# A change to a kernel

A Trainium2 kernel in raw Bass. Each change is traced through the code before it is run; then its result is given, and at the end why.

## The inputs

From the reference program:

~~~python
kernel_name = 'mk_macaron_d1_jaxref_r4_9a4957'
~~~

The reference program's inputs, by name, type and shape:

~~~text
L0_attn_x: float32 [4, 1024, 256]
L0_attn_ln_w: float32 [256]
L0_attn_ln_b: float32 [256]
L0_attn_W_in: float32 [256, 1120]
L0_attn_conv_w: float32 [4, 1, 544]
L0_attn_conv_b: float32 [544]
L0_attn_A_log: float32 [64]
L0_attn_Dp: float32 [64]
L0_attn_dt_bias: float32 [64]
L0_attn_rms_w: float32 [512]
L0_attn_W_out: float32 [512, 256]
L0_ffn_router_w: float32 [8, 256]
L0_ffn_w1: float32 [8, 256, 512]
L0_ffn_w2: float32 [8, 512, 256]
~~~

## The kernel

This version passes the check below. Parts that the changes do not touch are left out, as marked.

~~~python
import math
from contextlib import ExitStack
import concourse.bass as bass
from concourse import mybir
F32, F16, U8 = mybir.dt.float32, mybir.dt.float16, mybir.dt.uint8
U32, I32 = mybir.dt.uint32, mybir.dt.int32
ALU = mybir.AluOpType
ACT = mybir.ActivationFunctionType
AX = mybir.AxisListType
ds = bass.ds
P = 128
B, T, D = 4, 1024, 256
E, HID = 8, 512
QT = P // B
NT = B * T // P
KD, KH = D // P, HID // P
CAP = B * T + P
# ... lines 18 to 23 left out
DI, DS_, DC, NH = 512, 16, 4, 64
HP = DI // NH
NB = DI // P
# ... lines 27 to 30 left out
ROW = 2 * D + 6
# ... lines 32 to 40 left out
C_W = [P, P, QT, E, E, NS, NS, 2 * (NT + 1)]
C_OFF = [sum(C_W[:i]) for i in range(len(C_W) + 1)]
V_LNW, V_LNB, V_CW, V_CB, V_RMS, V_DTB, V_DP, V_AL = range(8)
V_W = [KD, KD, (NB + 1) * DC, NB + 1, NB, NH, NB, NH]
# ... lines 45 to 50 left out
    def __init__(self, eng, sem, per_tile, before=0):
        self.eng, self.sem, self.per, self.before = eng, sem, per_tile, before
# ... lines 53 to 60 left out
def build(nc, a, out):
    with ExitStack() as ctx:
        def sb(name, shape, dt=F32):
            return ctx.enter_context(nc.sbuf_tensor(name, shape, dt))
        def sem(name):
            return ctx.enter_context(nc.semaphore(name))
        banks = [ctx.enter_context(nc.psum_tensor(f"bank{i}", [P, 512], F32)) for i in range(6)]
        two_banks = ctx.enter_context(nc.psum_tensor("bank67", [P, 1024], F32))
        banks += [two_banks[:, 0:512], two_banks[:, 512:1024]]
        across = two_banks[:, 256:768]
# ... lines 71 to 73 left out
        X = sb("X", [P, NT * D])
# ... lines 75 to 86 left out
        turned_y = nc.dram_tensor("turned_y", (2 * P, DI), F32, kind="Internal").ap()
        ychosen = nc.dram_tensor("ychosen", (2 * NT * P + 2 * P * NS, D), F32, kind="Internal").ap()
        arena = sb("arena", [P, ARENA])
        used = [0]
        def carve(cols, dt=F32, rows=P):
            n = cols * (1 if dt != F16 else 0) or cols // 2
            at, used[0] = used[0], used[0] + n
            assert used[0] <= ARENA, used[0]
            v = arena[0:rows, at:at + n]
            return v if dt == F32 else v.bitcast(dt)
        past = carve(NS * E)
        used[0] = 0
        xh = [carve(2 * D) for p in range(4)]
        drow32 = [carve(GT_ * ROW // 2) for p in range(2)]
        drow = [t.bitcast(F16) for t in drow32]
        xT = [carve(2 * D) for p in range(2)]
# ... lines 103 to 132 left out
        xTh = [carve(4 * P, F16) for p in range(XIN)]
        xtail = [carve(ROW - 2 * D, F16) for p in range(XIN)]
        hr = [carve(HID) for p in range(2)]
        hq = [carve(HID) for p in range(2)]
        hh = [carve(HID, F16) for p in range(HB)]
        hl = [carve(HID, F16) for p in range(HB)]
        ysb = [carve(D) for p in range(YB)]
        used[0] = route_end
        stage = [carve(1024) for p in range(NSTAGE)]
        used[0] = 0
        yl = [carve(2 * D) for p in range(NYL)]
        yg = [sb(f"yg{p}", [P, 2 * D]) for p in range(2)]
        st = sb("st", [P, 6 * GT_])
        used[0] = 0
        R = carve(NH * QT)
        bd = carve(NH * B * HP)
# ... lines 149 to 154 stand in the diff
        wdt = sb("wdt", [P, KD * NH])
        wo = sb("wo", [P, NB * D])
        vec = sb("vec", [P, V_OFF[-1]])
        negA = sb("negA", [P, NH])
        xn = sb("xn", [P, D])
        xnT = [sb(f"xnT{p}", [P, D]) for p in range(2)]
        U = [sb(f"U{p}", [P, (NB + 1) * B * (QT + DC - 1)]) for p in range(2)]
        cv = [sb(f"cv{p}", [P, (NB + 1) * P]) for p in range(2)]
        th = sb("th", [P, (NB + 1) * P])
        bm = sb("bm", [B * DS_, P])
        cm = [sb(f"cm{p}", [2 * B * DS_, P]) for p in range(2)]
        bt = [sb(f"bt{p}", [P, B * DS_]) for p in range(2)]
        cb = [sb(f"cb{p}", [P, QT]) for p in range(2)]
        one = sb("one", [1, P])
        dtx = [sb(f"dtx{p}", [P, DI]) for p in range(2)]
        v_ = sb("v_", [P, NH])
        vabs = sb("vabs", [P, NH])
        e_ = sb("e_", [P, NH])
        q_ = sb("q_", [P, NH])
        a_ = sb("a_", [P, NH])
        dt_ = [sb(f"dt{p}", [P, NH]) for p in range(2)]
        a16 = [sb(f"a16{p}", [P, 2 * NH], F16) for p in range(2)]
        ee = sb("ee", [P, 2 * NH + NH // 2])
        Hs = sb("Hs", [2 * B * DS_, DI // 2])
# ... lines 179 to 185 stand in the diff
        ma = sb("ma", [P, 6 + 2 + 2 + 2 + 2])
        mss = sb("mss", [P, 3])
        s = {}
        def S(name):
            if name not in s:
                s[name] = sem(name)
            return s[name]
        def hold(eng, name):
            eng.sem_inc(S(f"held_{name}"), 1)
        def Xk(k):
            return X[:, ds(k * D, D)] if not isinstance(k, int) else X[:, k * D:(k + 1) * D]
        def tail(t):
            return t[:, 2 * D:ROW].bitcast(F32)
        def row(t, k, n):
            return t[:, ds(k * n, n)]
        xv = a["x"].rearrange("b (k t) d -> k b t d", t=QT)
        ov = out.rearrange("b (k t) d -> k b t d", t=QT)
        NCHUNK = E
        def sync_load(sp):
# ... lines 205 to 207 left out
            for g in range(NG):
                for b in range(B):
                    sp.dma_start(X[b * QT:(b + 1) * QT, g * GT_ * D:(g + 1) * GT_ * D].rearrange("t (k d) -> t k d", d=D),
                                 a["x"][b].rearrange("(k t) d -> t k d", t=QT)[:, g * GT_:(g + 1) * GT_, :])\
# ... lines 212 to 226 left out
        def split_high(act, k):
            n, hi, lo, raw = weight_part(k)
            act.wait_ge(S(f"stage_in{n % NSTAGE}"), 16 * (n // NSTAGE + 1))
            act.activation(hi, raw, ACT.Copy, scale=WSCALE).then_inc(S("high_done"), 1)
        def split_low(dve, k):
            n, hi, lo, raw = weight_part(k)
            dve.wait_ge(S("high_done"), k + 1)
            m = dve.scalar_tensor_tensor(out=lo, in0=raw, scalar=WSCALE, in1=hi, op0=ALU.mult, op1=ALU.subtract)
# ... lines 235 to 237 left out
        def route_dve(dve, r):
# ... lines 239 to 245 left out
            def stats(g):
                cs.at(g)
                if r == 0:
                    dve.wait_ge(S(f"x_in{g}"), 16 * B)
# ... lines 250 to 259 left out
                dve.tensor_scalar(row(var, g, GT_), v, EPS, None, ALU.add).then_inc(S("var"), 1)
            def norm(g):
                dve.wait_ge(S("rstd"), g0 + g + 1)
                for h in range(2):
# ... lines 264 to 267 left out
                    for x in range(2):
                        k = g * GT_ + 2 * h + x
                        m = dve.tensor_scalar(xh[q % 4][:, x * D:(x + 1) * D], Xk(k), row(mv, k, 2)[:, 0:1], row(rstd, k, 1),
                                              ALU.subtract, ALU.mult)
                    m.then_inc(S("xh"), 1)
            def low(g):
                d = drow[g % 2].rearrange("p (j c) -> p j c", c=ROW)
                for h in range(2):
                    q = 2 * g0 + pair(g, h)
                    dve.wait_ge(S("hi"), q + 1)
                    dve.tensor_tensor(d[:, 2 * h:2 * h + 2, D:2 * D], xh[q % 4].rearrange("p (j c) -> p j c", c=D),
                                      d[:, 2 * h:2 * h + 2, 0:D], ALU.subtract).then_inc(S("lo"), 1)
# ... lines 280 to 282 left out
            def choose(g):
# ... lines 284 to 298 left out
                cc.link(dve.tensor_tensor(ohb[g % 2][:, :].rearrange("p (j e) -> p j e", e=E), oh4[:, :, 0], oh4[:, :, 1],
                                          ALU.add))
                cc.done()
                dve.sem_inc(S("ohb"), 1)
            def place_rows(g):
# ... lines 304 to 307 left out
                cr.link(dve.tensor_tensor(rk4, banks[4 + p][:, 0:GT_ * E].rearrange("p (j e) -> p j e", e=E),
                                          counted[p][:, :].unsqueeze(1).to_broadcast([P, GT_, E]), ALU.add))
                dve.tensor_tensor(counted[1 - p][:, :], counted[p][:, :], banks[4 + p][:, GT_ * E:(GT_ + 1) * E], ALU.add)\
                    .then_inc(S("counted"), 1)
                for x in range(2):
                    m = dve.tensor_tensor(pr4[:, :, x], oh4[:, :, x], rk4, ALU.mult)
                cr.link(m)
                cr.link(dve.tensor_reduce(slotf[:, :], prod[:, :].rearrange("p (c e) -> p c e", e=E), AX.X, ALU.add))
                if g + g0 >= 2:
                    dve.wait_ge(S(f"scat_{p}"), 16 * 2 * GT_ * (g // 2) + r * RUN["scat"])
                first = drow32[p].rearrange("p (j c) -> p j c", c=ROW // 2)[:, :, D + 2]
# ... lines 319 to 321 left out
            def weights_of(g):
# ... lines 323 to 326 left out
                cw.link(dve.tensor_scalar(den[:, :], ed[p][:, :], 1.0, 2.0 * WSCALE, ALU.add, ALU.mult))
                cw.link(dve.reciprocal(wt[:, :, 0], den[:, :]))
                dve.tensor_tensor(wt[:, :, 1], wt[:, :, 0], ed[p][:, :], ALU.mult).then_inc(S("wts"), 1)
# ... lines 330 to 352 left out
            c2.link(dve.tensor_scalar(ntf[:, 0:E], cnt[:, :], float(P - 1), None, ALU.add))
# ... lines 354 to 357 left out
            for e in range(1, E):
                c2.link(dve.tensor_tensor(cum[:, e:e + 1], cum[:, e - 1:e], ntf[:, e:e + 1], ALU.add))
            c2.link(dve.tensor_scalar(skip[:, :], ntf[:, 0:E], -1.0, float(CAP // P), ALU.mult, ALU.add))
# ... lines 361 to 363 left out
            c2.link(dve.tensor_reduce(tabf[:, 0:NS], pv[:, :, 0:E - 1], AX.X, ALU.add))
            c2.link(dve.tensor_tensor(pv, pv, skip[:, :].unsqueeze(1).to_broadcast([P, NS, E]), ALU.mult))
            c2.link(dve.tensor_reduce(tabf[:, NS:2 * NS], pv, AX.X, ALU.add))
            c2.link(dve.tensor_tensor(tabf[:, NS:2 * NS], const(C_TAB), tabf[:, NS:2 * NS], ALU.add))
            units = tabf[0:1, NS:2 * NS].rearrange("o (w two) -> o w two", two=2)
            c2.link(dve.scalar_tensor_tensor(out=tabi[:, :], in0=units[:, :, 1], scalar=float(TWO), in1=units[:, :, 0],
                                             op0=ALU.mult, op1=ALU.add))
            c2.link(dve.tensor_tensor(octf[:, 0:NS], tabf[0:1, 0:NS], cst[0:1, C_OFF[C_OCT]:C_OFF[C_OCT] + NS], ALU.mult))
            c2.link(dve.tensor_reduce(octf[:, NS:], octf[:, 0:NS].rearrange("o (w j) -> o w j", j=PACK), AX.X, ALU.add))
# ... lines 373 to 375 left out
        def route_act(act, r):
            g0 = r * NG
            def turned_rows(g):
                for h in range(2):
# ... lines 380 to 383 left out
                    act.activation(xT[h][:, :], banks[h][:, :], ACT.Copy).then_inc(S("xt"), 1)
            def rows(g):
# ... lines 386 to 389 left out
                for h in range(2):
                    q = 2 * g0 + pair(g, h)
                    act.wait_ge(S("xh"), q + 1)
                    act.activation(d[:, 2 * h:2 * h + 2, 0:D], xh[q % 4].rearrange("p (j c) -> p j c", c=D), ACT.Copy)\
                        .then_inc(S("hi"), 1)
                tk = const(C_TOK).rearrange("p (k two) -> p k two", two=2)[:, g * GT_:(g + 1) * GT_]
                act.activation(drow32[p].rearrange("p (j c) -> p j c", c=ROW // 2)[:, :, D:D + 2], tk, ACT.Copy)\
# ... lines 397 to 490 left out
        def pads(eng, r, experts):
            eng.wait_ge(S("zrow_set"), 2)
            eng.wait_ge(S("pad"), 1 + r * RUN["pad"])
            for e in experts:
                at = eng.value_load(padi[0:1, e:e + 1], min_val=0, max_val=(E - 1) * CAP + B * T)
                eng.dma_start(disp[ds(at, P), :], zrow[:, :]).then_inc(S("padded"), 16)
        def experts_sync(sp, r):
# ... lines 498 to 507 left out
            for t in range(NS):
# ... lines 509 to 518 left out
                sp.dma_start(xTh[t % XIN].rearrange("p (c t) -> p c t", t=P), disp[ds(at, P), 0:2 * D], transpose=True)\
                    .then_inc(S(f"xin_{t % XIN}"), 16)
                sp.dma_start(xtail[t % XIN], disp[ds(at, P), 2 * D:ROW]).then_inc(S(f"xtail_{t % XIN}"), 16)
# ... lines 522 to 528 left out
        def experts_pe(pe, r):
# ... lines 530 to 563 left out
            def down(t):
# ... lines 565 to 568 left out
                o = banks[4 + t % 2][:, 0:D]
                where = places(t, [2 * ((2 + i) * WN + c * D) for c in range(KH) for i in range(2)], AT)
                for c in range(KH):
                    hi, lo = hh[t % HB][:, c * P:(c + 1) * P], hl[t % HB][:, c * P:(c + 1) * P]
                    for n_, (x, w) in enumerate(((hi, "h"), (hi, "l"), (lo, "h"))):
                        mm = pe.matmul(o, x, chunk(where, 2 * ((2 + "hl".index(w)) * WN + c * D), D),
# ... lines 575 to 583 left out
        def experts_act(act, r):
# ... lines 585 to 596 left out
            def yout(t):
# ... lines 598 to 601 left out
                act.activation(ysb[t % YB][:, :], banks[4 + t % 2][:, 0:D], ACT.Copy).then_inc(S("ysb"), 1)
# ... lines 603 to 607 left out
        def experts_dve(dve, r):
            def take(t):
# ... lines 610 to 614 left out
                dve.tensor_scalar(place[t % 2][:, :], x[:, 2:3], tabf[:, t:t + 1], x[:, 0:1],
                                  ALU.not_equal, ALU.add).then_inc(S("place"), 1)
                dve.wait_ge(S("place"), n + 1)
                dve.scalar_tensor_tensor(out=didx[:, t % NIDX:t % NIDX + 1], in0=x[:, 1:2], scalar=float(2 * P * t),
                                         in1=place[t % 2][:, :], op0=ALU.mult, op1=ALU.add).then_inc(S("didx"), 1)
            def low(t):
# ... lines 621 to 624 left out
                dve.tensor_tensor(hq[t % 2][:, :], hr[t % 2][:, :], hr[t % 2][:, :], ALU.mult).then_inc(S("hq"), 1)
# ... lines 626 to 644 left out
        def combine_dve(dve, r):
            for k in range(NT):
                y = yl[k % NYL]
                dve.wait_ge(S(f"yl_{k % NYL}"), 16 * (k // NYL + 1))
                dve.scalar_tensor_tensor(out=Xk(k), in0=y[:, 0:D], scalar=row(wts, 2 * k, 1), in1=Xk(k),
                                         op0=ALU.mult, op1=ALU.add).then_inc(S("xhalf"), 1)
                dve.wait_ge(S("xhalf"), k + 1)
                dve.scalar_tensor_tensor(out=Xk(k), in0=y[:, D:2 * D], scalar=row(wts, 2 * k + 1, 1), in1=Xk(k),
                                         op0=ALU.mult, op1=ALU.add).then_inc(S("yl_used"), 1)
        def vc(i, j=0, n=None):
            return vec[:, V_OFF[i] + j:V_OFF[i] + j + (n or V_W[i])]
        def heads(ap, n):
            return ap.unsqueeze(2).to_broadcast([ap.shape[0], NH, n])
        def by_head(ap):
            return ap.rearrange("p (h e) -> p h e", h=NH)
        def taps(p, lo, n):
            return U[p][:, :].rearrange("p (j b t) -> p j b t", b=B, t=QT + DC - 1)[:, :, :, lo:lo + n]
# ... lines 662 to 666 left out
        def after(eng, name, count):
            if count > 0:
                eng.wait_ge(S(name), count)
        def inside(k):
            return 0 <= k < NT
        NTAP = (DC - 1) * (NB + 1)
        TG = QT // 4
        FIRST, LAST = -5, NT + 1
        v_ps = banks[0][:, 2 * P:2 * P + NH]
        sums_ps = banks[0][:, 2 * P + NH:2 * P + 3 * NH + NH // 2]
        cb_ps, bt_ps = banks[2][:, P:P + QT], banks[2][:, P + QT:P + QT + B * DS_]
        def by_heads(g):
# ... lines 679 to 685 stand in the diff
                dve.tensor_scalar(wo[:, j * D:(j + 1) * D], wo[:, j * D:(j + 1) * D], vc(V_RMS, j, 1), None, ALU.mult)\
# ... lines 687 to 693 stand in the diff
            ca = Chain(dve, S("m_chain_a"), 2)
            cb_ = Chain(dve, S("m_chain_b"), len(LOG1P) + 3)
            def stats(k):
                ca.at(k)
                dve.wait_ge(S("m_xsum"), 32 * (k + 1))
                ca.link(dve.bn_stats(ma[:, 0:6], Xk(k)))
                hold(dve, "dve")
                ca.link(dve.bn_aggr(ma[:, 6:8], ma[:, 0:6]))
                ca.done()
                dve.tensor_scalar(ma[:, 8:9], ma[:, 7:8], EPS, None, ALU.add)
                dve.tensor_scalar(ma[:, 9:10], ma[:, 7:8], 1.0 + EPS, EPS * EPS, ALU.mult, ALU.add).then_inc(S("m_va"), 1)
            def norm(k):
                dve.wait_ge(S("m_ra"), k + 1)
                after(dve, "m_xm", k)
                dve.tensor_scalar(xn[:, :], Xk(k), ma[:, 6:7], ma[:, 11:12], ALU.subtract, ALU.mult).then_inc(S("m_xn"), 1)
                dve.tensor_scalar(ma[:, 12:13], ma[:, 10:11], 1.0, None, ALU.add).then_inc(S("m_shift"), 1)
                dve.scalar_tensor_tensor(out=ma[:, 13:14], in0=ma[:, 6:7], scalar=-1.0, in1=ma[:, 10:11],
                                         op0=ALU.mult, op1=ALU.mult).then_inc(S("m_shift"), 1)
            def steps(k):
# ... lines 713 to 715 left out
                cb_.link(dve.tensor_scalar(q_[:, :], e_[:, :], LOG1P[-1], None, ALU.mult))
                for c in LOG1P[-2::-1]:
                    cb_.link(dve.scalar_tensor_tensor(out=q_[:, :], in0=q_[:, :], scalar=c, in1=e_[:, :], op0=ALU.add, op1=ALU.mult))
                cb_.link(dve.scalar_tensor_tensor(out=dt_[p][:, :], in0=v_[:, :], scalar=0.0, in1=q_[:, :], op0=ALU.max, op1=ALU.add))
                cb_.link(dve.scalar_tensor_tensor(out=a_[:, :], in0=dt_[p][:, :], scalar=DOWN, in1=negA[:, :],
                                                  op0=ALU.mult, op1=ALU.mult))
                cb_.link(dve.tensor_scalar(a_[:, :], a_[:, :], CLAMP * DOWN, ASCALE / DOWN, ALU.max, ALU.mult))
                high, rest = a16[p][:, 0:NH], a16[p][:, NH:2 * NH]
# ... lines 724 to 727 left out
            def conv(k):
                p = k % 2
                dve.wait_ge(S("m_U"), k + 1)
                dve.wait_ge(S("m_Ub"), k + 1)
                for c in range(DC - 1):
                    for j in range(NB + 1):
                        o = cv[p][:, j * P:(j + 1) * P].rearrange("p (b t) -> p b t", t=QT)
                        if c:
                            dve.wait_ge(S("m_tap"), k * NTAP + ((c - 1) * (NB + 1) + j + 1))
                        dve.scalar_tensor_tensor(out=o, in0=taps(p, c, QT)[:, j], scalar=vc(V_CW, j * DC + c, 1), in1=o,
                                                 op0=ALU.mult, op1=ALU.add).then_inc(S("m_tap"), 1)
            def silu(k):
                p = k % 2
                dve.wait_ge(S("m_th"), k + 1)
                dve.scalar_tensor_tensor(out=th[:, :], in0=th[:, :], scalar=1.0, in1=cv[p][:, :],
                                         op0=ALU.add, op1=ALU.mult).then_inc(S("m_si"), 1)
            def masked(k):
                n = B * DS_
                dve.wait_ge(S("m_si"), k + 1)
                dve.tensor_tensor(bm[:, :], th[0:n, NB * P:], const(C_HALF)[0:n, :], ALU.mult).then_inc(S("m_g"), 1)
                dve.tensor_tensor(cm[k % 2][0:n, :], th[n:2 * n, NB * P:], const(C_HALF)[n:2 * n, :], ALU.mult)\
                    .then_inc(S("m_g"), 1)
            def pairs(k):
                dve.wait_ge(S("m_cbp"), k + 1)
                dve.tensor_tensor(cb[k % 2][:, :], cb_ps, const(C_QM), ALU.mult).then_inc(S("m_cb"), 1)
            def stepped(k):
                p = k % 2
                dve.wait_ge(S("m_xsp"), k + 1)
                dve.tensor_tensor(by_head(dtx[p][:, :]), by_head(banks[4][:, :]), heads(dt_[p][:, :], HP), ALU.mult)\
                    .then_inc(S("m_dtx"), 1)
            def gate_in(k):
                dve.wait_ge(S("m_tz"), k + 1)
# ... lines 760 to 789 stand in the diff
                u = by_heads(g)
                dve.tensor_tensor(u, u, cb[k % 2][:, g * TG:(g + 1) * TG].unsqueeze(1).to_broadcast([P, NH, TG]), ALU.mult)\
                    .then_inc(S("m_M"), 1)
            def gate(k):
                p = k % 2
                dve.wait_ge(S("m_sum"), 16 * (k + 1))
                dve.wait_ge(S("m_gz"), k + 1)
                dve.tensor_tensor(G[:, :], yi[p][:, :], gz[p][:, :], ALU.mult).then_inc(S("m_G"), 1)
            for i in range(FIRST, LAST):
# ... lines 799 to 805 stand in the diff
                if inside(i):
                    decays(i, 0)
# ... lines 808 to 814 stand in the diff
                if inside(i):
                    decays(i, 2)
                    decays(i, 3)
                if inside(i + 1):
                    conv(i + 1)
                if inside(i):
                    gate_in(i)
                if inside(i + 1):
                    silu(i + 1)
                    masked(i + 1)
                if inside(i + 2):
                    steps(i + 2)
                if inside(i + 1):
                    pairs(i + 1)
                    stepped(i + 1)
# ... lines 830 to 837 stand in the diff
                pool.tensor_tensor(ma[:, 10:12], ma[:, 8:10], mhalf[:, 0:2], ALU.pow).then_inc(S("m_ra"), 1)
            def rms(k):
                pool.wait_ge(S("m_ss"), k + 1)
                hold(pool, "pool")
                pool.tensor_scalar(mss[:, 1:2], mss[:, 0:1], 1.0 / DI, 4.0 * EPS, ALU.mult, ALU.add)\
                    .then_inc(S("m_ms"), 1)
                pool.wait_ge(S("m_ms"), k + 1)
                after(pool, "m_x", k)
                hold(pool, "pool")
                pool.tensor_tensor(mss[:, 2:3], mss[:, 1:2], mhalf[:, 0:1], ALU.pow).then_inc(S("m_rr"), 1)
            def add_out(k):
# ... lines 849 to 883 stand in the diff
                    sp.dma_start(bd[b * QT:(b + 1) * QT, b * DI:(b + 1) * DI], dtx[k % 2][b * QT:(b + 1) * QT, :])\
                        .then_inc(S("m_bd"), 16)
            def move(k):
                p = k % 2
                whole = turned_y[p * P:(p + 1) * P, :]
                after(sp, "m_sum", 16 * (k - 1))
                sp.wait_ge(S("m_y1"), k + 1)
                for j in range(4):
                    sp.dma_start(whole.rearrange("(b t) (j c) -> j t b c", b=B, j=4)[j],
                                 y1[j * QT:(j + 1) * QT, :].rearrange("t (b c) -> t b c", b=B)).then_inc(S("m_yw"), 16)
            all_stored(sp, 0)
            sp.dma_start(upto[:, :], a["upto"]).then_inc(S("m_upto"), 16)
            for i in range(FIRST, LAST):
                if inside(i):
                    move(i)
                if inside(i + 5):
                    load(i + 5)
                if inside(i + 1):
# ... lines 902 to 908 stand in the diff
                act.wait_ge(S(f"yg_{p}"), 16 * (k // 2 + 1))
                for j in range(2):
                    act.activation(yg[p][:, j * D:(j + 1) * D], yg[p][:, j * D:(j + 1) * D], ACT.Identity,
                                   scale=row(wts, 2 * k + j, 1)).then_inc(S("m_yg"), 1)
            def sums(k):
                act.wait_ge(S("m_ep"), k + 1)
                after(act, "m_Hd", k)
                act.activation(ee[:, :], sums_ps, ACT.Exp, scale=1.0 / ASCALE).then_inc(S("m_ee"), 1)
            def decays(k, g):
                act.wait_ge(S("m_Lp"), 4 * k + g + 1)
                if g == 0:
                    after(act, "m_intra", k)
                act.activation(by_heads(g), banks[5 - g % 2][:, :].rearrange("p (t h) -> p h t", h=NH), ACT.Exp, scale=1.0 / ASCALE)\
                    .then_inc(S("m_L"), 1)
            def squares(k):
                act.wait_ge(S("m_G"), k + 1)
                act.activation(tz[:, :], G[:, :], ACT.Square, accum_out=mss[:, 0:1]).then_inc(S("m_ss"), 1)
            def turned_gate(k):
                act.wait_ge(S("m_GTp"), k + 1)
                after(act, "m_o", k)
                act.activation(GT[:, :], banks[1][:, :], ACT.Copy).then_inc(S("m_GT"), 1)
            def gate_in(k):
                act.wait_ge(S("m_z"), k + 1)
                after(act, "m_ss", k)
                after(act, "m_gz", k)
# ... lines 934 to 937 left out
            def normed(k):
                act.wait_ge(S("m_xT"), k + 1)
                after(act, "m_z", k - 1)
# ... lines 941 to 944 left out
            def out_of_heads(k):
                after(act, "m_yw", 64 * k)
                act.wait_ge(S("m_intra"), k + 1)
                act.activation(y1[:, :].rearrange("t (b r e) -> t r b e", b=B, e=HP),
                               banks[6][:, :].rearrange("t (r b e) -> t r b e", b=B, e=HP), ACT.Copy).then_inc(S("m_y1"), 1)
            def tanh_conv(k):
                act.wait_ge(S("m_tap"), (k + 1) * NTAP)
                after(act, "m_xsp", k)
                after(act, "m_xdp", k)
                after(act, "m_g", 2 * k)
                act.activation(th[:, :], cv[k % 2][:, :], ACT.Tanh, scale=0.5).then_inc(S("m_th"), 1)
            def steps(k):
                act.wait_ge(S("m_dtp"), k + 1)
                after(act, "m_a", 2 * k)
                act.activation(vabs[:, :], v_ps, ACT.Abs).then_inc(S("m_abs"), 1)
                act.activation(v_[:, :], v_ps, ACT.Copy).then_inc(S("m_v"), 1)
                act.wait_ge(S("m_abs"), k + 1)
# ... lines 962 to 968 stand in the diff
                act.wait_ge(S("m_bcp"), k + 1)
                after(act, "m_g", 2 * (k - 1))
                act.activation(cv[p][:, NB * P:], banks[2][:, 0:P], ACT.Identity, scale=vc(V_CW, NB * DC + DC - 1, 1),
                               bias=vc(V_CB, NB, 1))
                act.activation(taps(p, DC - 1, QT)[:, NB], banks[2][:, 0:P].rearrange("p (b t) -> p b t", t=QT),
                               ACT.Copy).then_inc(S("m_Ub"), 1)
            def channels(k):
                p = k % 2
                act.wait_ge(S("m_up"), k + 1)
                after(act, "m_g", 2 * (k - 1))
                after(act, "m_tap", (k - 1) * NTAP)
                for j in range(NB):
                    act.activation(cv[p][:, j * P:(j + 1) * P], banks[1][:, j * P:(j + 1) * P], ACT.Identity,
                                   scale=vc(V_CW, j * DC + DC - 1, 1), bias=vc(V_CB, j, 1))
                act.activation(taps(p, DC - 1, QT)[:, 0:NB], banks[1][:, :].rearrange("p (j b t) -> p j b t", b=B, t=QT),
                               ACT.Copy).then_inc(S("m_U"), 1)
            def spread_c(k):
                act.wait_ge(S("m_g"), 2 * (k + 1))
                after(act, "m_inter", k - 1)
                n = B * DS_
                act.activation(cm[k % 2][n:2 * n, :], cm[k % 2][0:n, :], ACT.Copy).then_inc(S("m_cm"), 1)
            def finish(k):
                act.wait_ge(S("m_o"), k + 1)
# ... lines 992 to 997 stand in the diff
                act.activation(bt[k % 2][:, :], bt_ps, ACT.Copy).then_inc(S("m_bt"), 1)
# ... lines 999 to 1009 stand in the diff
                    squares(i - 1)
                    turned_gate(i - 1)
                if inside(i):
                    gate_in(i)
                if inside(i + 2):
                    shifted(i + 2)
                    normed(i + 2)
# ... lines 1017 to 1022 left out
                    channels_bc(i + 2)
                if inside(i - 1):
                    finish(i - 1)
                if inside(i + 2):
                    channels(i + 2)
                if inside(i + 1):
                    spread_c(i + 1)
                    turned_b(i + 1)
# ... lines 1031 to 1038 stand in the diff
                    ww = w[:, c * n + lo:c * n + lo + (n if tokens_first else P)]
                    m = pe.matmul(o, x if tokens_first else ww, ww if tokens_first else x, start=c == 0,
                                  stop=last and c == KD - 1)
                return m
            def sums(k):
                p = k % 2
                pe.wait_ge(S("m_a"), 2 * (k + 1))
                after(pe, "m_ee", k)
                if inside(k + 1):
                    pe.wait_ge(S("m_v"), k + 2)
                for r in range(2):
                    rows = slice(r * B * DS_, (r + 1) * B * DS_)
                    for n in range(2):
                        part = a16[p][:, n * NH + r * NH // 2:n * NH + (r + 1) * NH // 2]
                        pe.matmul(sums_ps[rows, 2 * NH:], chunk16[:, rows], part, start=n == 0, stop=n == 1)
                for i, mask in enumerate((upto16, past16)):
                    for n in range(2):
# ... lines 1056 to 1062 stand in the diff
                    rows = slice(r * B * DS_, (r + 1) * B * DS_)
                    m = pe.matmul(across[:, r * DI // 2:(r + 1) * DI // 2], cm[k % 2][rows, :], Hs[rows, :], start=True, stop=True)
                m.then_inc(S("m_inter"), 1)
            def decays(k, g):
                p = k % 2
                if g == 0:
                    after(pe, "m_x", k - 1)
# ... lines 1070 to 1073 left out
                for t in range(g * TG, (g + 1) * TG):
                    o = banks[5 - g % 2][:, (t - g * TG) * NH:(t - g * TG + 1) * NH]
                    for n in range(2):
                        m = pe.matmul(o, upto[:, t * P:(t + 1) * P], a16[p][:, n * NH:(n + 1) * NH], start=n == 0, stop=n == 1)
                m.then_inc(S("m_Lp"), 1)
            def state(k):
                pe.wait_ge(S("m_yi"), k + 1)
                pe.wait_ge(S("m_dtxw"), k + 1)
                pe.wait_ge(S("m_bt"), k + 1)
                for r in range(2):
                    m = pe.matmul(banks[7][r * B * DS_:(r + 1) * B * DS_, 0:DI // 2], bt[k % 2][:, :],
                                  dtxw[:, r * DI // 2:(r + 1) * DI // 2], start=True, stop=True)
                m.then_inc(S("m_sp"), 1)
            def gate_in(k):
                pe.wait_ge(S("m_yd"), k + 1)
                proj(banks[3][:, :], wz, DI, 0, k % 2, True).then_inc(S("m_z"), 1)
            def turned_gate(k):
                pe.wait_ge(S("m_G"), k + 1)
                if inside(k + 2):
                    pe.wait_ge(S("m_U"), k + 3)
                for j in range(NB):
                    m = pe.transpose(banks[1][:, j * P:(j + 1) * P], G[:, j * P:(j + 1) * P], ident)
                m.then_inc(S("m_GTp"), 1)
            def project_out(k):
# ... lines 1098 to 1100 left out
                for j in range(NB):
                    m = pe.matmul(banks[5][:, 0:D], GT[:, j * P:(j + 1) * P], wo[:, j * D:(j + 1) * D],
                                  start=j == 0, stop=j == NB - 1)
                m.then_inc(S("m_o"), 1)
            def turned_norm(k):
                pe.wait_ge(S("m_xn"), k + 1)
                after(pe, "m_ee", k - 1)
# ... lines 1108 to 1110 left out
            def project_steps(k):
                pe.wait_ge(S("m_xnT"), k + 1)
                after(pe, "m_v", k)
                proj(v_ps, wdt, NH, 0, k % 2, True, last=False)
                pe.matmul(v_ps, one[:, :], vc(V_DTB)[0:1, :], start=False, stop=True).then_inc(S("m_dtp"), 1)
            def project_bc(k):
                pe.wait_ge(S("m_xnT"), k + 1)
                after(pe, "m_Ub", k)
                after(pe, "m_cb", k - 1)
                after(pe, "m_bt", k - 1)
                proj(banks[2][:, 0:P], wbc, P, 0, k % 2, False).then_inc(S("m_bcp"), 1)
            def project_in(k):
                pe.wait_ge(S("m_xnT"), k + 1)
                after(pe, "m_U", k)
                after(pe, "m_GT", k - 2)
                for j in range(NB):
                    m = proj(banks[1][:, j * P:(j + 1) * P], wx, DI, j * P, k % 2, False)
                m.then_inc(S("m_up"), 1)
            def intra(k):
                pe.wait_ge(S("m_bd"), 16 * B * (k + 1))
                after(pe, "m_y1", k)
                pe.wait_ge(S("m_yi"), k + 1)
                pe.wait_ge(S("m_M"), 4 * (k + 1))
                by_t = R[:, :].rearrange("p (h t) -> p h t", t=QT)
                by_b = bd[:, :].rearrange("p (b h e) -> p h b e", b=B, e=HP)
                for r in range(NH // 4):
                    for j in range(4):
                        h = j * (NH // 4) + r
                        m = pe.matmul(banks[6][j * QT:(j + 1) * QT, r * B * HP:(r + 1) * B * HP], by_t[:, h], by_b[:, h],
                                      start=True, stop=True)
                m.then_inc(S("m_intra"), 1)
            def turned_channels(k):
                pe.wait_ge(S("m_si"), k + 1)
                after(pe, "m_L", 4 * k)
                for j in range(NB):
                    m = pe.transpose(banks[4][:, j * P:(j + 1) * P], th[:, j * P:(j + 1) * P], ident)
                m.then_inc(S("m_xsp"), 1)
            def pairs(k):
                n = B * DS_
                pe.wait_ge(S("m_g"), 2 * (k + 1))
                after(pe, "m_cb", k)
                after(pe, "m_bt", k)
                if inside(k + 1):
                    pe.wait_ge(S("m_Ub"), k + 2)
                for b in range(B):
                    pe.matmul(cb_ps, bm[:, :], cm[k % 2][0:n, b * QT:(b + 1) * QT], start=b == 0, stop=b == B - 1)
                pe.transpose(bt_ps, bm[:, :], ident[0:n, 0:n]).then_inc(S("m_cbp"), 1)
            def skipped(k):
                after(pe, "m_gz", k)
                for j in range(NB):
                    m = pe.matmul(banks[3][:, j * P:(j + 1) * P], th[:, j * P:(j + 1) * P], diagD[:, j * P:(j + 1) * P],
                                  start=True, stop=True)
                m.then_inc(S("m_xdp"), 1)
            pe.wait_ge(S("m_upto"), 16)
            for i in range(FIRST, LAST):
                if inside(i):
# ... lines 1167 to 1170 left out
                    state(i)
# ... lines 1172 to 1185 left out
                if inside(i + 1):
                    turned_channels(i + 1)
                    pairs(i + 1)
                    skipped(i + 1)
        def store_out(act):
            n = 4
            for g in range(NT // n):
                act.wait_ge(S("yl_used"), n * (g + 1))
                for b in range(B):
                    act.dma_start(out[b].rearrange("(k t) d -> t k d", t=QT)[:, g * n:(g + 1) * n, :],
                                  X[b * QT:(b + 1) * QT, g * n * D:(g + 1) * n * D].rearrange("t (k d) -> t k d", d=D))\
                        .then_inc(S("stored"), 16)
            act.wait_ge(S("stored"), 16 * B * (NT // n))
# ... lines 1199 to 1237 left out
def constants():
# ... lines 1239 to 1241 left out
    same = p // QT == q // QT
    parts = {
        C_ID: p == q,
        C_HALF: np.where(p < B * DS_, 0.25, 0.5) * (p % (B * DS_) // DS_ == q // QT),
        C_QM: p % QT <= np.arange(QT)[None, :],
# ... lines 1247 to 1254 left out
    c16 = np.concatenate([p == q, p < q, np.ones((P, P), bool), same & (p <= q), same & (p > q),
                          p // QT == q % (B * DS_) // DS_], axis=1).astype(np.float16)
    s_, t = np.arange(P)[None, None, :], np.arange(QT)[None, :, None]
    r_ = np.arange(P)[:, None, None]
    upto = (r_ // QT == s_ // QT) & (r_ > s_) & (r_ % QT <= t)
    return np.ascontiguousarray(c32), c16, upto.reshape(P, QT * P).astype(np.float16)
def kernel(**inputs):
# ... lines 1262 to 1267 left out
    channels = np.concatenate([np.arange(DI), DI + np.arange(2 * DS_).reshape(2, 1, DS_).repeat(B, 1).ravel()])
    cw = g["attn_conv_w"][:, 0, channels].reshape(DC, NB + 1, P).transpose(2, 1, 0).reshape(P, -1)
    cbias = g["attn_conv_b"][channels].reshape(NB + 1, P).T
    rows = [np.broadcast_to(g[n], (P, NH)) for n in ("attn_dt_bias", "attn_A_log")]
    vectors = np.concatenate([g["attn_ln_w"].reshape(KD, P).T, g["attn_ln_b"].reshape(KD, P).T, cw, cbias,
                              g["attn_rms_w"].reshape(NB, P).T, rows[0],
                              g["attn_Dp"].repeat(HP).reshape(NB, P).T, rows[1]], axis=1)
    arrays = {
        "x": g["attn_x"], "router": g["ffn_router_w"].T, "w1": g["ffn_w1"], "w2": g["ffn_w2"],
        "wz": W[:, 0:DI], "wx": W[:, DI:2 * DI],
        "wbc": W[:, 2 * DI:][:, np.arange(2 * DS_).reshape(2, 1, DS_).repeat(B, 1).ravel()],
        "wdt": W[:, -NH:], "wo": g["attn_W_out"], "vectors": vectors,
# ... lines 1280 to 1285 left out
    out = nc.dram_tensor("out", (B, T, D), F32, kind="ExternalOutput").ap()
# ... lines 1287 to 1289 left out
~~~

## The check

Each version is built for the chip and then run in the instruction-level simulator with its race detector on. The run must end, and the outputs must be finite and agree with the reference within bounds. A version can fail by a data race, a semaphore race, a deadlock, NaN or inf, wrong values, a read of memory that it has not written, or a refusal by the build. The simulator fills memory that was never written with NaN and refuses most reads of bytes that still belong to an earlier tile. The race detector takes semaphore waits and drains, with what follows from them, as order. Queue order serves between TensorE's matmuls and transposes, except in the row-tile case below; on another engine it does not order a compute instruction's write after an earlier compute instruction's read, whatever the distance. It also counts as data races, when nothing orders them, two engines on one PSUM bank and 32-partition quadrant, reads included; two matmuls from different row tiles of one tiling mode into one bank and quadrant; and two Pool instructions in which different Q7 cores both read or both write the same 16 partitions, the cores being counted from each operand's start partition. A wait on an engine's compute instruction covers its earlier compute instructions. Most reads of SBUF or PSUM bytes last written under another tensor's name are refused, padding included.

## Change 1, to the kernel above

~~~diff
--- before.py
+++ after.py
@@ -149,6 +149,7 @@
         upto = carve(QT * P, F16)
         GT = carve(DI)
         diagD = carve(DI)
+        xo = [carve(D), sb("xo", [P, D])]
         wz = sb("wz", [P, KD * DI])
         wx = sb("wx", [P, KD * DI])
         wbc = sb("wbc", [P, KD * P])
@@ -179,7 +180,8 @@
         dtxw = sb("dtxw", [P, DI])
         yi = [sb(f"yi{p}", [P, DI]) for p in range(2)]
         y1 = sb("y1", [P, DI])
-        xo = [sb(f"xo{p}", [P, D]) for p in range(2)]
+        hn = sb("hn", [2 * B * DS_, DI // 2])
+        yc = sb("yc", [P, DI])
         tz = sb("tz", [P, DI])
         gz = [sb(f"gz{p}", [P, DI]) for p in range(2)]
         G = sb("G", [P, DI])
@@ -679,7 +681,7 @@
             return R[:, :].rearrange("p (h t) -> p h t", t=QT)[:, :, g * TG:(g + 1) * TG]
         def mamba_dve(dve):
             dve.wait_ge(S("m_in"), 16 * 6)
-            dve.memset(Hs[:, :], 0.0).then_inc(S("m_state"), 1)
+            dve.memset(Hs[:, :], 0.0).then_inc(S("m_alog"), 1)
             dve.memset(one[:, :], 1.0).then_inc(S("m_one"), 1)
             dve.tensor_scalar(negA[:, :], vc(V_AL), A_LOG_MAX, None, ALU.min).then_inc(S("m_alog"), 1)
             for j in range(NB):
@@ -687,7 +689,7 @@
                     .then_inc(S("m_wo"), 1)
             for j in range(NB):
                 dve.tensor_scalar(diagD[:, j * P:(j + 1) * P], ident, vc(V_DP, j, 1), 0.5, ALU.mult, ALU.mult)\
-                    .then_inc(S("m_diagD"), 1)
+                    .then_inc(S("m_wo"), 1)
             dve.wait_ge(S("m_expA"), 1)
             dve.tensor_scalar(negA[:, :], negA[:, :], -1.0, None, ALU.mult).then_inc(S("m_negA"), 1)
             dve.wait_ge(S("m_negA"), 1)
@@ -760,30 +762,23 @@
                 dve.scalar_tensor_tensor(out=gz[k % 2][:, :], in0=tz[:, :], scalar=1.0, in1=banks[3][:, :],
                                          op0=ALU.add, op1=ALU.mult).then_inc(S("m_gz"), 1)
             def carried(k):
+                after(dve, "m_car", 16 * k)
                 dve.wait_ge(S("m_inter"), k + 1)
                 dve.wait_ge(S("m_ee"), k + 1)
-                dve.tensor_tensor(by_head(yi[k % 2][:, :]), by_head(across), heads(ee[:, 0:NH], HP), ALU.mult)\
+                dve.tensor_tensor(by_head(yc[:, :]), by_head(across), heads(ee[:, 0:NH], HP), ALU.mult)\
                     .then_inc(S("m_yi"), 1)
             def weighted(k):
                 dve.wait_ge(S("m_ee"), k + 1)
                 dve.wait_ge(S("m_dtx"), k + 1)
                 dve.tensor_tensor(by_head(dtxw[:, :]), by_head(dtx[k % 2][:, :]), heads(ee[:, NH:2 * NH], HP), ALU.mult)\
                     .then_inc(S("m_dtxw"), 1)
-            def skipped(k):
-                p = k % 2
-                dve.wait_ge(S("m_xdp"), k + 1)
-                dve.wait_ge(S("m_yi"), k + 1)
-                dve.tensor_tensor(yi[p][:, :], yi[p][:, :], banks[3][:, :], ALU.add).then_inc(S("m_yd"), 1)
             def faded(k):
                 dve.wait_ge(S("m_inter"), k + 1)
                 dve.wait_ge(S("m_ee"), k + 1)
+                after(dve, "m_state", 16 * k)
                 by_half = Hs[:, :].rearrange("p (h e) -> p h e", e=HP)
                 dve.tensor_tensor(by_half, by_half, ee[:, 2 * NH:].unsqueeze(2).to_broadcast([P, NH // 2, HP]), ALU.mult)\
                     .then_inc(S("m_Hd"), 1)
-            def state(k):
-                dve.wait_ge(S("m_sp"), k + 1)
-                dve.wait_ge(S("m_Hd"), k + 1)
-                dve.tensor_tensor(Hs[:, :], Hs[:, :], banks[7][:, 0:DI // 2], ALU.add).then_inc(S("m_state"), 1)
             def decays(k, g):
                 dve.wait_ge(S("m_L"), 4 * k + g + 1)
                 dve.wait_ge(S("m_cb"), k + 1)
@@ -799,7 +794,6 @@
                 if inside(i):
                     carried(i)
                     weighted(i)
-                    skipped(i)
                     faded(i)
                 if inside(i + 2):
                     stats(i + 2)
@@ -808,7 +802,6 @@
                 if inside(i - 1):
                     gate(i - 1)
                 if inside(i):
-                    state(i)
                     decays(i, 1)
                 if inside(i + 2):
                     norm(i + 2)
@@ -830,8 +823,8 @@
         def mamba_pool(pool):
             pool.wait_ge(S("m_in"), 16 * 6)
             all_stored(pool, 0)
-            pool.memset(taps(1, QT, DC - 1), 0.0).then_inc(S("m_hist_set"), 1)
-            pool.memset(bd[:, :], 0.0).then_inc(S("m_bd_set"), 1)
+            pool.memset(taps(1, QT, DC - 1), 0.0).then_inc(S("m_zeroed"), 1)
+            pool.memset(bd[:, :], 0.0).then_inc(S("m_zeroed"), 1)
             def deviation(k):
                 pool.wait_ge(S("m_va"), k + 1)
                 hold(pool, "pool")
@@ -849,35 +842,47 @@
                 pool.wait_ge(S("m_x"), k + 1)
                 pool.wait_ge(S("m_xm"), k + 1)
                 pool.dma_start(Xk(k), xo[k % 2][:, :], accum_op=ALU.add).then_inc(S("m_xout"), 16)
+            def add_carried(k):
+                pool.wait_ge(S("m_yd"), k + 1)
+                pool.wait_ge(S("m_yi"), k + 1)
+                pool.dma_start(yi[k % 2][:, :], yc[:, :], accum_op=ALU.add).then_inc(S("m_car"), 16)
+            def add_state(k):
+                pool.wait_ge(S("m_hn"), k + 1)
+                pool.wait_ge(S("m_Hd"), k + 1)
+                pool.dma_start(Hs[:, :], hn[:, :], accum_op=ALU.add).then_inc(S("m_state"), 16)
             def add_turned(k):
                 p = k % 2
                 pool.wait_ge(S("m_yw"), 64 * (k + 1))
-                pool.wait_ge(S("m_yd"), k + 1)
+                pool.wait_ge(S("m_car"), 16 * (k + 1))
                 pool.dma_start(yi[p][:, :], turned_y[p * P:(p + 1) * P, :], accum_op=ALU.add).then_inc(S("m_sum"), 16)
             def add_choice(k, j):
                 pool.wait_ge(S("m_yg"), 2 * k + j + 1)
                 after(pool, "m_xsum", 16 * (2 * k + j))
                 pool.dma_start(Xk(k), yg[k % 2][:, j * D:(j + 1) * D], accum_op=ALU.add).then_inc(S("m_xsum"), 16)
             for i in range(FIRST, LAST):
+                if inside(i):
+                    add_carried(i)
                 if inside(i + 3):
                     add_choice(i + 3, 0)
                 if inside(i + 2):
                     deviation(i + 2)
                 if inside(i + 3):
                     add_choice(i + 3, 1)
+                if inside(i):
+                    add_state(i)
                 if inside(i - 1):
                     rms(i - 1)
+                if inside(i):
+                    add_turned(i)
                 if inside(i - 1):
                     add_out(i - 1)
-                if inside(i):
-                    add_turned(i)
         def mamba_sync(sp):
             def load(k):
                 after(sp, "m_xsum", 32 * (k - 1))
                 sp.dma_start(yg[k % 2][:, :], chosen(k)).then_inc(S(f"yg_{k % 2}"), 16)
             def spread(k):
                 if k == 0:
-                    sp.wait_ge(S("m_bd_set"), 1)
+                    sp.wait_ge(S("m_zeroed"), 2)
                 sp.wait_ge(S("m_dtx"), k + 1)
                 after(sp, "m_intra", k)
                 for b in range(B):
@@ -902,7 +907,7 @@
                     spread(i + 1)
         def mamba_act(act):
             act.wait_ge(S("m_in"), 16 * 6)
-            act.wait_ge(S("m_alog"), 1)
+            act.wait_ge(S("m_alog"), 2)
             act.activation(negA[:, :], negA[:, :], ACT.Exp).then_inc(S("m_expA"), 1)
             def choices(k):
                 p = k % 2
@@ -962,7 +967,7 @@
                 act.activation(e_[:, :], vabs[:, :], ACT.Exp, scale=-1.0).then_inc(S("m_e"), 1)
             def channels_bc(k):
                 p = k % 2
-                act.wait_ge(S("m_U"), k) if k else act.wait_ge(S("m_hist_set"), 1)
+                act.wait_ge(S("m_U"), k) if k else act.wait_ge(S("m_zeroed"), 1)
                 after(act, "m_Ub", k)
                 after(act, "m_tap", (k - 1) * NTAP)
                 act.activation(taps(p, 0, DC - 1), taps(1 - p, QT, DC - 1), ACT.Copy)
@@ -992,6 +997,14 @@
                 act.wait_ge(S("m_rr"), k + 1)
                 after(act, "m_xout", 16 * (k - 1))
                 act.activation(xo[k % 2][:, :], banks[5][:, 0:D], ACT.Identity, scale=mss[:, 2:3]).then_inc(S("m_x"), 1)
+            def skipped(k):
+                act.wait_ge(S("m_xdp"), k + 1)
+                after(act, "m_G", k - 1)
+                act.activation(yi[k % 2][:, :], banks[3][:, :], ACT.Copy).then_inc(S("m_yd"), 1)
+            def state(k):
+                act.wait_ge(S("m_sp"), k + 1)
+                after(act, "m_state", 16 * k)
+                act.activation(hn[:, :], banks[7][:, 0:DI // 2], ACT.Copy).then_inc(S("m_hn"), 1)
             def turned_b(k):
                 act.wait_ge(S("m_cbp"), k + 1)
                 act.wait_ge(S("m_cb"), k + 1)
@@ -999,11 +1012,13 @@
             for i in range(FIRST, LAST):
                 if inside(i):
                     sums(i)
+                    skipped(i)
                     decays(i, 0)
                     decays(i, 1)
                 if inside(i + 4):
                     choices(i + 4)
                 if inside(i):
+                    state(i)
                     decays(i, 2)
                     decays(i, 3)
                 if inside(i - 1):
@@ -1031,8 +1046,7 @@
         def mamba_pe(pe):
             pe.wait_ge(S("m_in"), 16 * 6)
             pe.wait_ge(S("m_one"), 1)
-            pe.wait_ge(S("m_wo"), NB)
-            pe.wait_ge(S("m_diagD"), NB)
+            pe.wait_ge(S("m_wo"), 2 * NB)
             def proj(o, w, n, lo, xp, tokens_first, last=True):
                 for c in range(KD):
                     x = xnT[xp][:, c * P:(c + 1) * P]
@@ -1056,7 +1070,7 @@
                         m = pe.matmul(sums_ps[:, i * NH:(i + 1) * NH], mask, a16[p][:, n * NH:(n + 1) * NH], start=n == 0, stop=n == 1)
                 m.then_inc(S("m_ep"), 1)
             def inter(k):
-                pe.wait_ge(S("m_state"), k + 1)
+                pe.wait_ge(S("m_state"), 16 * k) if k else pe.wait_ge(S("m_alog"), 2)
                 pe.wait_ge(S("m_cm"), k + 1)
                 after(pe, "m_y1", k)
                 for r in range(2):
~~~

### Trace

1. The hunks in order.
 - `xo[0]` moves into `arena` after `diagD`; `xo[1]` stays a tensor.
 - `hn` [128, 256] and `yc` [128, 512] are new.
 - The `Hs` memset increments `m_alog`, and the `diagD` ops increment `m_wo`.
 - DVE `carried` writes `yc` and waits on `m_car`. DVE `skipped` and `state` go, and `faded` waits on `m_state`.
 - The Pool memsets share `m_zeroed`.
 - Pool gains `add_carried` (`yi += yc`) and `add_state` (`Hs += hn`). `add_turned` waits on `m_car` and moves before `add_out`.
 - SP and ACT waits are renamed.
 - ACT gains `skipped` (bank 3 to `yi`) and `state` (bank 7 to `hn`).
 - PE waits `m_wo` at 2*NB, and `inter` waits `m_state` at 16k or `m_alog` at 2.

2. Arena columns: R 64*32 = 2048, bd 2048, upto 2048, GT 512, diagD 512, so `xo[0]` holds 7168 to 7424. ARENA's value is left out. Outside the arena, growth is 1 KiB (`hn`) + 2 KiB (`yc`) - 1 KiB (`xo[0]`) = 2 KiB per partition, and the total cannot be formed.

3. Can `xo[0]` overwrite earlier arena data? Its first write is `finish(0)`, after `act.wait_ge(S("m_rr"), k + 1)`. Pool raises `m_rr` after `all_stored(pool, 0)`, so the old stores precede it. The reuse in the second routing run, against the DMA of k=30 that reads `xo[0]`, rests on omitted route lines and is not settled by the print.

4. Startup counts. `m_alog` gets two DVE increments, from the memset of `Hs` and from `negA`. ACT and PE both wait for 2. `m_wo` gets 4+4 = 8, and PE waits for 2*NB = 8. `m_zeroed`: ACT's `channels_bc(0)` needs the taps memset, the first increment, and waits for 1; SP needs `bd` and waits for 2. Could the bd memset supply the 1? The Trainium skill's GPSIMD page has each Q7 core start N+1 only after its share of N, and an instruction completes when all cores have. The bd memset therefore cannot complete first, and the counts hold.

5. Is `Hs` ordered for `faded(0)`, where `after(dve, "m_state", 0)` emits nothing? `faded(0)` waits `m_inter` 1. PE `inter(0)` waited `m_alog` 2, which covers the memset. The same wait orders PE's read before the in-place fade.

6. The `Hs` loop. k=0: fade gives `m_Hd` 1; ACT copies bank 7 for `m_hn` 1; the Pool DMA brings `m_state` to 16. k=1: `inter(1)`, `faded(1)` and ACT `state(1)` all wait for 16. k=31: they wait for 496. `add_state(k+1)` needs `m_Hd` k+2, hence `m_state` 16(k+1), so two DMAs never share that semaphore in flight. The accumulate has no other access to `Hs` beside it: the next PE read and DVE write wait for the full count, which the DMA page demands.

7. The `yi` chain. ACT `skipped(k)` overwrites `yi[k%2]` after `m_G` k-1, meaning gates 0..k-2 are done, so the old reader is gone. For k=0 and 1 there is no old reader. `add_carried` waits `m_yd` and `m_yi`, both k+1; `add_turned` waits `m_car` 16(k+1); `gate(k)` waits `m_sum` 16(k+1). The sum is skip + carried + turned, as before. `carried(k)` rewrites `yc` only after `m_car` 16k, so that semaphore has one DMA in flight as well.

8. Can `m_sum` mix two DMAs? `add_turned(k+1)` needs `m_yw` 64(k+2), hence `m_y1`, `m_intra` and `m_M` 4(k+2). The last of those is DVE `decays(k+1,3)`, queued after `gate(k)`, which waited `m_sum` 16(k+1). The increments stay apart.

9. PSUM. Bank 3: PE `skipped` writes, ACT reads after `m_xdp`, and PE `gate_in` overwrites after `m_yd`. The next `skipped` waits `m_gz`, which follows both the ACT tanh and the DVE read. Bank 7: DVE reads `across`, PE `state` waits `m_yi`, ACT reads after `m_sp`, and `inter(k+1)` waits `m_state`, which follows `m_hn`. ACT and DVE never meet there. Both new copies read PSUM and write fp32 SBUF, legal for ACT; the DMAs touch SBUF only.

10. What did DVE's removed `m_sp` wait protect? `weighted(k+1)` rewrites `dtxw`. `carried(k+1)` waits `m_inter` k+2, after PE `state(k)` through `m_state`, `m_hn` and `m_sp`. `stepped(i+1)` rewrites `dtx`, which `weighted(i-1)` read: `m_inter` i+1 follows `m_sp` i, and PE `state(i-1)` waited `m_dtxw` i. SP's reading of `dtx` is covered by `gate(i-1)` through `m_sum`, `m_intra` and `m_bd`. `bt` is rewritten two trips later, after ACT `state` waited `m_sp`.

11. PE's old `m_state` wait also covered DVE up to `state(k-1)`. The new one covers DVE through `faded(k-1)` by `m_Hd`. Between them lie `stats`, `decays(k-1,0)` and `gate(k-2)`, whose products reach PE through `m_xn`, `m_M` and `m_G`. The last bank 3 read, `gate_in(k-2)`, is earlier still. `ee` is rewritten after `m_Hd`, behind all three readers.

12. Deadlock, trip i. ACT: `sums`, `skipped` (PE of trip i-1, gate of i-2), `decays` 0 and 1, `choices(i+4)` (load issued in trip i-1 after `m_xsum` 32(i+3), Pool trip i-1), then `state(i)`. PE `state(i)` sits behind omitted lines; even all four PE decay groups before it would need only ACT groups 0 and 1 to free banks 5 and 4, both queued earlier. Pool: `add_carried`, choices, deviation and `add_state` need only early DVE and ACT work.

13. Does `add_turned(i)` before `add_out(i-1)` close a cycle? `m_yw` 64(i+1) needs `out_of_heads(i)`. ACT `finish(i-1)` needs `m_rr`, which `rms(i-1)` supplies earlier, and `m_xout` 16(i-2), which is `add_out(i-3)` from trip i-2. PE `decays(i,0)` needs `m_x` i-1. Nothing needs `add_out(i-1)`. At i=NT only `rms(31)` and `add_out(31)` run. No cycle appears.

14. Other DVE rewrites: `ma` in `stats` follows `m_inter` and `m_ee`, both kept in `carried`, after PE and ACT of the previous trip; `dt_` follows `m_dtx` in `weighted`; `gz` follows through `m_ee`; `cb` follows through `m_sum`.

15. The forecast is a pass. The riskiest new access is the accumulate `Hs[:, :] += hn`, closed by `m_Hd` and `m_hn` before it and by `pe.wait_ge(S("m_state"), 16 * k)` after it. The remaining doubt is `xo[0]` against the second routing run and the space total, both in omitted lines.

Verdict before the run: it passes the check (chance of passing: 80 in 100).

### Result

The version passed the check. It also gave the right result on a Trainium2 chip.

## Why change 1 passed

A near version failed with a semaphore race:

~~~text
SemaphoreRace: DVE (I-11949) waits for semaphore $152 m_sum >= 32, which can be met by Pool (I-8746) (incremented it to 32) and also by Pool (I-8749) (incremented it to 48): on hardware the wait may pass after either.
~~~

From that version to this one (the hunks that bear on the fault; 15 others are left out):

~~~diff
--- before.py
+++ after.py
@@ -762,7 +763,8 @@
                                          op0=ALU.add, op1=ALU.mult).then_inc(S("m_gz"), 1)
             def carried(k):
+                after(dve, "m_car", 16 * k)
                 dve.wait_ge(S("m_inter"), k + 1)
                 dve.wait_ge(S("m_ee"), k + 1)
-                dve.tensor_tensor(by_head(yc[k % 2][:, :]), by_head(across), heads(ee[:, 0:NH], HP), ALU.mult)\
+                dve.tensor_tensor(by_head(yc[:, :]), by_head(across), heads(ee[:, 0:NH], HP), ALU.mult)\
                     .then_inc(S("m_yi"), 1)
             def weighted(k):
@@ -789,5 +788,5 @@
             def gate(k):
                 p = k % 2
-                dve.wait_ge(S("m_sum"), 32 * (k + 1))
+                dve.wait_ge(S("m_sum"), 16 * (k + 1))
                 dve.wait_ge(S("m_gz"), k + 1)
                 dve.tensor_tensor(G[:, :], yi[p][:, :], gz[p][:, :], ALU.mult).then_inc(S("m_G"), 1)
@@ -848,9 +846,13 @@
                 pool.wait_ge(S("m_yd"), k + 1)
                 pool.wait_ge(S("m_yi"), k + 1)
-                pool.dma_start(yi[k % 2][:, :], yc[k % 2][:, :], accum_op=ALU.add).then_inc(S("m_sum"), 16)
+                pool.dma_start(yi[k % 2][:, :], yc[:, :], accum_op=ALU.add).then_inc(S("m_car"), 16)
+            def add_state(k):
+                pool.wait_ge(S("m_hn"), k + 1)
+                pool.wait_ge(S("m_Hd"), k + 1)
+                pool.dma_start(Hs[:, :], hn[:, :], accum_op=ALU.add).then_inc(S("m_state"), 16)
             def add_turned(k):
                 p = k % 2
                 pool.wait_ge(S("m_yw"), 64 * (k + 1))
-                pool.wait_ge(S("m_sum"), 32 * k + 16)
+                pool.wait_ge(S("m_car"), 16 * (k + 1))
                 pool.dma_start(yi[p][:, :], turned_y[p * P:(p + 1) * P, :], accum_op=ALU.add).then_inc(S("m_sum"), 16)
             def add_choice(k, j):
@@ -888,5 +892,5 @@
                 p = k % 2
                 whole = turned_y[p * P:(p + 1) * P, :]
-                after(sp, "m_sum", 32 * (k - 1))
+                after(sp, "m_sum", 16 * (k - 1))
                 sp.wait_ge(S("m_y1"), k + 1)
                 for j in range(4):
~~~

The accumulate chain into `yi` could most easily have broken. In the near version `add_carried` and `add_turned` both raised `m_sum`, and `gate(0)` waited for 32. `add_turned(0)` brings it to 32. `add_carried(1)` needs only `m_yd` and `m_yi` at 2, and DVE queues `carried(1)` before `gate(0)`. Its DMA could therefore take `m_sum` to 48 before that wait had passed, or raise it to 32 before the DMA of `add_turned(0)` had landed. The message shows exactly these values, 32 and 48; that its two Pool ids are `add_turned(0)` and `add_carried(1)` is likely.

The passing version gives the carried sum its own `.then_inc(S("m_car"), 16)`, and only `add_turned` raises `m_sum`. `add_turned(k+1)` waits for `m_yw` at 64(k+2). That needs `m_y1` and `m_intra` at k+2 and `m_M` at 4(k+2), whose last increment is `decays(k+1, 3)`, queued on DVE after `gate(k)`, which waited for 16(k+1). `m_car` stays single because `carried(k+1)` begins with `after(dve, "m_car", 16 * (k + 1))` in effect, before it raises the `m_yi` that `add_carried(k+1)` needs.

The message supplies the rule that a wait must not be meetable by a later unordered increment; the DMA page of the Trainium skill gives the hardware ground, that DMAs in flight on one semaphore can fill each other's count.

The trace in hindsight. Step 8 decided it, with step 7 for `m_car`: both test whether two DMAs can be in flight on one semaphore, the near version's fault. Step 13 overstates: "Nothing needs `add_out(i-1)`". ACT `finish(i+1)` waits for `m_xout` 16i, which includes it; that wait lies in a later trip, so no cycle follows. Steps 2 and 3 left the space total and the reuse of `xo[0]` to unprinted lines; the build and the clean run settle both for this version. Step 12 allowed for unprinted PE lines, and step 9's bank 3 claim leans on the unprinted body of ACT `gate_in`.

To carry over. When two accumulating DMAs per trip feed one buffer, check for each semaphore whether the next trip's DMA can raise it while ordered neither after this trip's wait nor after the increments that wait counts, tracing the later DMA's waits back to the waiting engine's queue.
